# A change to a kernel

A Trainium2 kernel in Tile. Each change is traced through the code before it is run; then its result is given, and at the end why.

## The inputs

From the reference program:

~~~python
kernel_name = 'mk_seq_preln_d2_jaxref_r8_7c1e3d'
~~~

The reference program's inputs, by name, type and shape:

~~~text
L0_attn_x: float32 [8, 512, 256]
L0_attn_Wq: float32 [256, 256]
L0_attn_Wk: float32 [256, 64]
L0_attn_Wv: float32 [256, 64]
L0_attn_Wo: float32 [256, 256]
L0_ffn_router_w: float32 [32, 256]
L0_ffn_w_gate: float32 [32, 256, 96]
L0_ffn_w_up: float32 [32, 256, 96]
L0_ffn_w_down: float32 [32, 96, 256]
L1_attn_w_qkv: float32 [256, 768]
L1_attn_b_qkv: float32 [768]
L1_attn_w_out: float32 [256, 256]
L1_attn_b_out: float32 [256]
L1_ffn_gate_w: float32 [16, 256]
L1_ffn_w1: float32 [16, 176, 256]
L1_ffn_w2: float32 [16, 256, 176]
L1_ffn_w3: float32 [16, 176, 256]
L1_ffn_sw1: float32 [352, 256]
L1_ffn_sw2: float32 [256, 352]
L1_ffn_sw3: float32 [352, 256]
~~~

## The kernel

This version passes the check below. Parts that the changes do not touch are left out, as marked.

~~~python
from contextlib import ExitStack
import concourse.bass as bass
import concourse.tile as tile
from concourse import mybir
from concourse._compat import with_exitstack
F32 = mybir.dt.float32
BF16 = mybir.dt.bfloat16
I32 = mybir.dt.int32
U32 = mybir.dt.uint32
AF = mybir.ActivationFunctionType
ALU = mybir.AluOpType
AX = mybir.AxisListType
ENG = mybir.EngineType
P = 128
NB, T, D = 8, 512, 256
NT = T // P
ND = D // P
H, HKV, DH = 16, 4, 16
NG = 4
NCK = H // NG
# ... lines 21 to 27 left out
SPLIT = (4, 6)
# ... lines 29 to 60 left out
BANKS = [[0], [1, 3], [2]]
QOFF = {0: (0, 0), 1: (1, 0), 3: (1, 3 * P), 2: (2, 0)}
NGAP = NCK * len(BANKS)
LEAST = (0.0, 1.6, 1.2)
SUM_LO, SUM_HI = 1e-20, 1e30
def segments(n, inner, width):
    out, at, end = [], n * P, min((n + 1) * P, width)
    while at < end:
        e = at // inner
        stop = min(end, (e + 1) * inner)
        out.append((e, at - n * P, stop - n * P))
        at = stop
# ... lines 73 to 88 left out
):
    nc = tc.nc
    PSUM = bass.MemoryType.PSUM
    cpool = ctx.enter_context(tc.tile_pool(name="const", bufs=1, reuse_waits="tile"))
    xpool = ctx.enter_context(tc.tile_pool(name="x", bufs=1, reuse_waits="tile"))
    gpool = ctx.enter_context(tc.tile_pool(name="gate_up", bufs=1, reuse_waits="tile"))
    rpool = ctx.enter_context(tc.tile_pool(name="routes", bufs=NB, reuse_waits="tile"))
# ... lines 96 to 102 left out
    nc.gpsimd.affine_select(
        out=upper16, in_=ones16, pattern=[[1, P]], compare_op=ALU.is_gt, fill=0.0, base=0, channel_multiplier=-1
# ... lines 105 to 114 left out
    nc.gpsimd.affine_select(
        out=causal, in_=ones16, pattern=[[1, P]], compare_op=ALU.is_ge, fill=0.0, base=0, channel_multiplier=-1
# ... lines 117 to 126 left out
    x_after = [drp.tile([NB, P, NT * D], F32, tag=f"x_after{n}", name=f"x_after{n}") for n in range(2)]
# ... lines 128 to 168 left out
    bias1 = cpool.tile([P, BBW], F32, tag="bias1", name="bias1")
    nc.sync.dma_start(out=bias1, in_=b1)
    tpool = ctx.enter_context(tc.tile_pool(name="tiles", bufs=1, reuse_waits="tile"))
    class Layer:
        def __init__(self, n, part, seqs, n_e, k, gu):
            self.n, self.part, self.seqs, self.n_e, self.k, self.gu = n, part, seqs, n_e, k, gu
            self.name = f"{n}{part}"
            self.w_r = rw[:, : ND * E0] if n == 0 else rw[:, ND * E0 :]
            self.cap = len(seqs) * T + P
            self.most_tiles = len(seqs) * T * k // P + n_e
            self.n_tiles = len(seqs) * T * k // P + n_e // 2 + (6 if n_e > 16 else 4)
            name = self.name
            self.width = D + n_e
            self.xg = drp.tile([n_e * self.cap + P, self.width], F32, tag=f"xg{name}", name=f"xg{name}")
            self.yg = drp.tile([self.most_tiles * P, D], F32, tag=f"yg{name}", name=f"yg{name}")
            self.slab = cpool.tile([P, n_e], F32, tag=f"slab{name}", name=f"slab{name}")
            nc.gpsimd.iota(
                self.slab, [[self.cap, n_e]], base=1, channel_multiplier=0, allow_small_or_imprecise_dtypes=True
            )
            self.next = cpool.tile([P, n_e], F32, tag=f"next{name}", name=f"next{name}")
            nc.vector.tensor_copy(self.next, self.slab)
            self.shift = cpool.tile([P, n_e], F32, tag=f"shift{name}", name=f"shift{name}")
            def routes(what, width, dtype):
                return {
                    b: rpool.tile([P, NT, width], dtype, tag=f"{what}{n}", name=f"{what}{n}_{b}") for b in seqs
                }
            self.keys, self.chosen = routes("key", n_e, F32), routes("chosen", n_e, BF16)
        def tiles(self, again):
            return self.most_tiles if again else self.n_tiles
        def group(self, again):
            return f"{'again' if again else 'rows'}{self.name}"
    lays, fines = [], []
    for n, (n_e, k, gu) in enumerate(((E0, K0, GU0), (E1, K1, GU1))):
        parts = (range(SPLIT[n]), range(SPLIT[n], NB))
        lays.append([Layer(n, part, seqs, n_e, k, gu) for part, seqs in enumerate(parts)])
        fine = cpool.tile([P, NCK * NT * NG], F32, tag=f"fine{n}", name=f"fine{n}")
        nc.gpsimd.memset(fine, 1.0)
        fines.append(fine)
    most = max(lay.most_tiles for both in lays for lay in both)
    overs = cpool.tile([1, 4], F32, tag="overs", name="overs")
    numbers = tpool.tile([P, most + 1], F32, tag="numbers", name="numbers")
    nc.gpsimd.iota(numbers, [[1, most + 1]], base=0, channel_multiplier=0, allow_small_or_imprecise_dtypes=True)
    firsts = tpool.tile([1, most], F32, tag="firsts", name="firsts")
    nc.vector.tensor_scalar(firsts, numbers[:1, :most], float(P), None, ALU.mult)
    def lay_of(n, b):
        return lays[n][b >= SPLIT[n]]
    def inverse_root(var, lnp, name):
        v = lnp.tile([P, NT], F32, tag="v", name=f"v_{name}")
        nc.vector.tensor_scalar(v, var, LN_EPS, None, ALU.add)
        bits = lnp.tile([P, NT], I32, tag="bits", name=f"bits_{name}")
        nc.vector.tensor_scalar(bits, v.bitcast(I32), 1, None, ALU.arith_shift_right)
        r = lnp.tile([P, NT], F32, tag="rstd", name=f"rstd_{name}")
        nc.vector.tensor_scalar(r.bitcast(I32), bits, -1.0, float(0x5F3759DF), ALU.mult, ALU.add)
        w = lnp.tile([P, NT], F32, tag="w", name=f"w_{name}")
        for _ in range(3):
            nc.vector.scalar_tensor_tensor(w, r, -0.5, r, ALU.mult, ALU.mult)
            nc.vector.tensor_tensor(w, w, v, ALU.mult)
            nc.vector.scalar_tensor_tensor(r, w, 1.5, r, ALU.add, ALU.mult)
        return r
    def layernorm(x, lnp, name, tag="xn", bufs=1, spare=0, behind=None):
        stats = lnp.tile([P, NT, 6], F32, tag="stats", name=f"stats_{name}")
        mv = lnp.tile([P, NT, 2], F32, tag="mv", name=f"mv_{name}")
        for t in range(NT):
            with tc.issue_after(behind) if behind else ExitStack():
                nc.vector.bn_stats(out=stats[:, t, :], in_=x[:, t, :])
            nc.vector.bn_aggr(out=mv[:, t, :], in_=stats[:, t, :])
        rstd = inverse_root(mv[:, :, 1], lnp, name)
        xn = lnp.tile([P, NT, D + spare], F32, tag=tag, name=f"xn_{name}", bufs=bufs)
        for t in range(NT):
            nc.vector.tensor_scalar(
# ... lines 239 to 247 stand in the diff
            tr = bank(f"xT_{name}_{c}")
            for t in range(NT):
                nc.tensor.transpose(tr[:, t * P : (t + 1) * P], xn[:, t, c * P : (c + 1) * P], ident)
            nc.scalar.copy(xT[:, c, :], tr)
            yield 0.5
        yield -0.6
        return xT
    def ffn_parts(smp, bank):
        def route(n, b, xn, xT, name, again):
            lay = lay_of(n, b)
            n_e, k, group = lay.n_e, lay.k, lay.group(again)
            lg = bank(f"lg_{name}")[:, : NT * n_e].rearrange("p (t e) -> p t e", t=NT)
            for t in range(NT):
                for c in range(ND):
                    nc.tensor.matmul(
                        lg[:, t, :], xT[:, c, t * P : (t + 1) * P], lay.w_r[:, c * n_e : (c + 1) * n_e],
                        start=(c == 0), stop=(c == ND - 1),
                    )
            yield 1.9
            top = smp.tile([P, NT], F32, tag="top", name=f"top_{name}")
            nc.vector.tensor_reduce(top, lg, AX.X, ALU.max)
            spare = 0 if k == 8 else 8
            ev = smp.tile([P, NT, n_e + spare], F32, tag="ev", name=f"ev_{name}")
            if spare:
                nc.vector.memset(ev, -1.0)
            pe = ev[:, :, :n_e]
            nc.vector.tensor_tensor(pe, lg, top.unsqueeze(2).to_broadcast([P, NT, n_e]), ALU.subtract)
            nc.scalar.activation(pe, pe, AF.Exp)
            yield -0.4
            best = smp.tile([P, NT, 8], F32, tag="best", name=f"best_{name}")
            rest = smp.tile([P, NT, n_e + spare], F32, tag="rest", name=f"rest_{name}")
            for t in range(NT):
                nc.vector.max(out=best[:, t, :], in_=pe[:, t, :])
            if spare:
                nc.vector.memset(best[:, :, k:], -1.0)
            for t in range(NT):
                nc.vector.match_replace(
                    out=rest[:, t, :], in_to_replace=best[:, t, :], in_values=ev[:, t, :], imm_value=-2.0
                )
            yield -0.4
            chosen = lay.chosen[b]
            nc.vector.tensor_scalar(chosen, rest[:, :, :n_e], -1.5, None, ALU.is_lt)
            wt = xn[:, :, D : D + n_e]
            nc.vector.tensor_tensor(wt, pe, chosen, ALU.mult)
            den = smp.tile([P, NT], F32, tag="den", name=f"den_{name}")
            nc.vector.tensor_reduce(den, wt if k == K0 else pe, AX.X, ALU.add)
            nc.vector.reciprocal(den, den)
            nc.vector.tensor_tensor(wt, wt, den.unsqueeze(2).to_broadcast([P, NT, n_e]), ALU.mult)
            before = smp.tile([P, NT, n_e], BF16, tag="before", name=f"before_{name}")
            nc.vector.tensor_copy(before[:, 0, :], chosen[:, 0, :])
            for t in range(1, NT):
                nc.vector.tensor_tensor(before[:, t, :], before[:, t - 1, :], chosen[:, t, :], ALU.add)
            yield -0.4
            rk = bank(f"rk_{name}")[:, : (NT + 1) * n_e].rearrange("p (t e) -> p t e", e=n_e)
            for t in range(NT + 1):
                if t < NT:
                    nc.tensor.matmul(rk[:, t, :], upper16, chosen[:, t, :], start=True, stop=(t == 0))
                if t > 0:
                    nc.tensor.matmul(rk[:, t, :], ones16, before[:, t - 1, :], start=(t == NT), stop=True)
            key = lay.keys[b]
            nc.vector.tensor_tensor(
                key, rk[:, :NT, :], lay.next.unsqueeze(1).to_broadcast([P, NT, n_e]), ALU.add
            )
            nc.vector.tensor_tensor(lay.next, lay.next, rk[:, NT, :], ALU.add)
            nc.vector.tensor_tensor(key, key, chosen, ALU.mult)
            keys = smp.tile([P, NT, 8], F32, tag="keys", name=f"keys_{name}")
            for t in range(NT):
                nc.vector.max(out=keys[:, t, :], in_=key[:, t, :])
            rows = rpool.tile([P, NT, k], U32, tag=f"rows{n}", name=f"rows_{name}", bufs=4)
            nc.vector.tensor_scalar(rows, keys[:, :, :k], -1.0, 0.0, ALU.add, ALU.max)
# ... lines 318 to 326 left out
        def shared(w, xT, x, name):
            hs = smp.tile([P, NS, T], F32, tag="hs", name=f"hs_{name}", bufs=1)
            for n in range(NS):
                rows = min(P, IS1 - n * P)
                g, u = bank(f"sg_{name}_{n}"), bank(f"su_{name}_{n}")
                for o, base in ((g, 0), (u, ND * P)):
                    for c in range(ND):
                        at = base + c * P
                        nc.tensor.matmul(
                            o[:rows, :], w[:, n, at : at + rows], xT[:, c, :], start=(c == 0), stop=(c == ND - 1)
# ... lines 337 to 355 left out
    def general_parts(awp, lnp, atp, ptp, smp, bank, vbias1=None):
# ... lines 357 to 366 left out
        def project(w, lo, step, xn, name):
            o = bank(name)
            for c in range(ND):
                at = c * step + lo
                nc.tensor.matmul(o, w[:, at : at + P], xn[:, c, :], start=(c == 0), stop=(c == ND - 1))
            return o
        def project_v(w, lo, step, xn, name):
            o = bank(name).rearrange("p (t f) -> p t f", t=NT)
            for t in range(NT):
                for c in range(ND):
                    at = c * step + lo
                    nc.tensor.matmul(
                        o[:, t, :], xn[:, c, t * P : (t + 1) * P], w[:, at : at + P],
# ... lines 380 to 465 left out
        def attention0(b, w):
            x, name = xs[b], f"a0_{b}"
            xn = yield from turned(layernorm(x, lnp, name), lnp, bank, name)
# ... lines 469 to 488 left out
            for c in range(NCK):
# ... lines 490 to 496 left out
                yield from attend(qT, kT, v1, oT[:, c, :], f"{name}_{c}")
            project_out(w["o"], oT, x, name)
            yield
        def attention1(b, w):
            x, name = xs[b], f"a1_{b}"
            xn = yield from turned(layernorm(x, lnp, name), lnp, bank, name)
            bq, bk = (bias1[:, lo:hi] for lo, hi in (BB["q"], BB["k"]))
            oT = atp.tile([P, NCK, T], F32, tag="oT", name=f"oT_{name}", bufs=1)
            for c in range(NCK):
# ... lines 506 to 515 left out
                yield from attend(qT, kT, v1, oT[:, c, :], f"{name}_{c}", w["strict"])
# ... lines 517 to 519 left out
    class Attention:
        def __init__(self, n, late, ptp, ps, bank, wo, masked=None):
            self.n, self.fine, self.late, self.ptp, self.ps, self.bank, self.wo = n, fines[n], late, ptp, ps, bank, wo
            self.heads, self.otok, self.rec = {}, {}, {}
            self.last = None
            self.masked = masked
        def scores(self, b, c, n, probs):
            js, name = BANKS[n], f"a{self.n}_{b}_{c}_{n}"
# ... lines 528 to 530 left out
            for j in js:
                at = QOFF[j][1]
                for g in range(NG):
                    r = slice(32 * g, 32 * g + 32)
                    nc.tensor.matmul(
                        st[:, g, at : at + T - j * P], kT[r, j * P : (j + 1) * P], qT[r, j * P :],
# ... lines 537 to 541 left out
        def mask(self, n, probs):
            for j in BANKS[n]:
                d = probs[n][:, :, QOFF[j][1] : QOFF[j][1] + P]
                self.masked = nc.vector.tensor_tensor(
                    d, d, causal.unsqueeze(1).to_broadcast([P, NG, P]), ALU.mult
                ).ins
        def products(self, b, c, probs):
            late, name = self.late, f"a{self.n}_{b}_{c}"
            o = self.ps.tile([P, T], F32, tag="o", name=f"o_{name}", bufs=1)
            v1, v_at = self.heads[b](c)[2:]
            for step, j in enumerate((0, 1, 3, 2)):
                n, at = QOFF[j]
                for g in range(NG):
                    nc.tensor.matmul(
                        o[32 * g : 32 * g + 32, j * P :], v1[:, j, v_at + g * (DH + 1) :][:, :32],
                        probs[n][:, g, at : at + T - j * P], start=(step == 0), stop=(step == NT - 1),
                    )
            self.osb = late.tile([P, T], F32, tag="osb", name=f"osb_{name}", bufs=1)
            nc.scalar.copy(self.osb, o)
        def normalize(self, b, c, probs):
            late, name = self.late, f"a{self.n}_{b}_{c}"
            if c == 0:
                self.otok[b] = late.tile([P, NT, NCK, NG, DH], F32, tag="otok", name=f"otok_{name}", bufs=1)
                self.rec[b] = late.tile([P, NCK, NT, NG], F32, tag="rec", name=f"rec_{name}", bufs=2)
            ot = self.bank(f"ot_{name}")
            for t in range(NT):
                nc.tensor.transpose(ot[:, t * P : (t + 1) * P], self.osb[:, t * P : (t + 1) * P], ident)
            ot = ot.rearrange("p (t g d) -> p t g d", t=NT, g=NG)
            rec = self.rec[b][:, c, :, :]
            nc.vector.reciprocal(rec, ot[:, :, :, ONE])
            nc.vector.tensor_tensor(
                self.otok[b][:, :, c, :, :], ot[:, :, :, :DH],
                rec.unsqueeze(3).to_broadcast([P, NT, NG, DH]), ALU.mult,
            )
        def steps(self, b):
            for c in range(NCK):
                probs = {}
                for n in range(len(BANKS)):
                    self.scores(b, c, n, probs)
                    if self.last:
                        (self.products, self.normalize, lambda *_: None)[n](*self.last)
                    yield
                    self.mask(n, probs)
                self.last = (b, c, probs)
        def flush(self):
            self.products(*self.last)
            self.normalize(*self.last)
        def output(self, b, x):
            fine, name = self.fine, f"a{self.n}_{b}"
            recs = self.rec[b].rearrange("p c t g -> p (c t g)")
            nc.vector.scalar_tensor_tensor(fine, recs, 1.0 / SUM_HI, fine, ALU.is_ge, ALU.mult)
            nc.vector.scalar_tensor_tensor(fine, recs, 1.0 / SUM_LO, fine, ALU.is_le, ALU.mult)
            oT = self.late.tile([P, ND, T], F32, tag="oT", name=f"oT_{name}", bufs=1)
            flat = self.otok[b].rearrange("p t c g d -> p t (c g d)")
            for k in range(ND):
                tr = self.bank(f"oT_{name}_{k}")
                for t in range(NT):
                    nc.tensor.transpose(tr[:, t * P : (t + 1) * P], flat[:, t, k * P : (k + 1) * P], ident)
                nc.scalar.copy(oT[:, k, :], tr)
                yield 0.5
            yield -1.0
            for h in range(NT // 2):
                y = self.bank(f"y_{name}_{h}").rearrange("p (t d) -> p t d", t=2)
                for i in range(2):
                    t = 2 * h + i
                    for k in range(ND):
                        nc.tensor.matmul(
                            y[:, i, :], oT[:, k, t * P : (t + 1) * P], self.wo[:, k, :],
                            start=(k == 0), stop=(k == ND - 1),
                        )
                nc.vector.tensor_tensor(x[:, 2 * h : 2 * h + 2, :], x[:, 2 * h : 2 * h + 2, :], y, ALU.add)
                yield 1.75
    class Fill:
# ... lines 615 to 631 stand in the diff
            return max(cost, 0.0)
    def pipeline(att, before, after, t_before, t_after, share, ahead=None):
        def finish(b):
            yield from att.output(b, xs[b])
# ... lines 636 to 665 stand in the diff
    def load_out(pool, src, cols, load):
        wo = pool.tile([P, ND, D], F32, tag="wo", name="wo")
        lo, _ = cols["o"]
        for c in range(NCK):
            load(
                wo[c % 2 * 64 : c % 2 * 64 + 64, c // 2, :],
                src[:, lo + c * D : lo + (c + 1) * D].rearrange("(g r) f -> g r f", g=NG)[:, :DH, :],
            )
        return wo
    def v_tiles(pool, n, heads, engine):
        tiles = []
        for i in range(n):
            v1 = pool.tile([P, NT, heads * (DH + 1) + 32 - DH - 1], F32, tag="v1", name=f"v1_{i}", bufs=n)
            engine.memset(v1, 1.0)
            tiles.append(v1)
        return tiles
    def v_heads(v1, t, heads):
        return v1[:, t, : heads * (DH + 1)].rearrange("p (h d) -> p h d", d=DH + 1)[:, :, :DH]
    def fast0(awp, lnp, atp, late, ptp, ps, bank):
        ahead = {0: read_x(0, lnp)}
        wq = awp.tile([P, ND, D + 2 * HKV * DH], F32, tag="wqkv", name="wqkv0")
        lo, hi = A0["q"]
        q_in = lnp.tile([P, hi - lo], F32, tag="xT", name="q_in")
        nc.scalar.dma_start(out=q_in, in_=a0[:, lo:hi])
        q_in = q_in.rearrange("p (k m s g r) -> p k m s g r", k=ND, m=2, s=2, g=NG)
        for k in range(ND):
            q_out = wq[:, k, :D].rearrange("p (m g s d) -> p m g s d", m=2, g=NG, s=2)
            for s in range(2):
                nc.vector.tensor_copy(q_out[:, :, :, s, :], q_in[:, k, :, s, :, :DH])
        for n, which in enumerate("kv"):
            lo, hi = A0[which]
            kv_in = awp.tile([P, ND, NG, 32], F32, tag="kv_in", name=f"{which}_in", bufs=1)
            nc.scalar.dma_start(out=kv_in.rearrange("p k g r -> p (k g r)"), in_=a0[:, lo:hi])
            at = D + n * HKV * DH
            nc.vector.tensor_copy(
                wq[:, :, at : at + HKV * DH].rearrange("p k (g d) -> p k g d", g=HKV), kv_in[:, :, :, :DH]
            )
        wo = load_out(late, a0, A0, nc.sync.dma_start)
        turn = []
        for which in ("cos", "sin"):
            lo, hi = A0[which]
            f = awp.tile([DH, T], F32, tag="turnf", name=f"{which}f", bufs=1)
            nc.scalar.dma_start(out=f, in_=a0[:DH, lo:hi])
            tr = bank(f"{which}t")[:, : NT * DH].rearrange("p (t d) -> p t d", t=NT)
            for t in range(NT):
                nc.tensor.transpose(tr[:, t, :], f[:, t * P : (t + 1) * P], ident[:DH, :DH])
            w = awp.tile([P, NT, DH], F32, tag=which, name=f"{which}0")
            nc.vector.tensor_copy(w, tr)
            turn.append(w)
        cos, sin = turn
        v1s = v_tiles(awp, 2, NG, nc.gpsimd)
        n_h = H + HKV
        hf = DH // 2
        att = Attention(0, late, ptp, ps, bank, wo)
        def before(b):
            name = f"a0_{b}"
            yield from load_x(b, lnp, bank, ahead.pop(b))
            if b + 1 < NB:
# ... lines 724 to 730 stand in the diff
            kr = atp.tile([P, NT, NG, 2, DH], F32, tag="kr", name=f"kr_{name}", bufs=1)
            for t in range(NT):
                tok = bank(f"qkv_{name}_{t}")
                for k in range(ND):
                    nc.tensor.matmul(
                        tok[:, : D + 2 * HKV * DH], xn[:, k, t * P : (t + 1) * P], wq[:, k, :],
                        start=(k == 0), stop=(k == ND - 1),
                    )
                qk = tok[:, : n_h * DH].rearrange("p (h d) -> p h d", d=DH)
                a = atp.tile([P, n_h, DH], F32, tag="rota", name=f"rota_{name}_{t}")
                r = atp.tile([P, n_h, DH], F32, tag="rotb", name=f"rotb_{name}_{t}")
                nc.vector.tensor_tensor(a, qk, cos[:, t, :].unsqueeze(1).to_broadcast([P, n_h, DH]), ALU.mult)
                nc.vector.tensor_tensor(
                    r[:, :, :hf], qk[:, :, hf:], sin[:, t, :hf].unsqueeze(1).to_broadcast([P, n_h, hf]), ALU.mult
                )
                nc.vector.tensor_tensor(
                    r[:, :, hf:], qk[:, :, :hf], sin[:, t, hf:].unsqueeze(1).to_broadcast([P, n_h, hf]), ALU.mult
                )
                nc.vector.tensor_tensor(
                    qr[:, t, :].rearrange("p (h d) -> p h d", d=DH), a[:, :H, :], r[:, :H, :], ALU.add
                )
                shape = [P, HKV, 2, DH]
                nc.vector.tensor_tensor(
                    kr[:, t, :, :, :], a[:, H:, :].unsqueeze(2).to_broadcast(shape),
                    r[:, H:, :].unsqueeze(2).to_broadcast(shape), ALU.add,
                )
                nc.vector.tensor_copy(
                    v_heads(v1, t, NG), tok[:, n_h * DH :][:, : HKV * DH].rearrange("p (g d) -> p g d", g=HKV)
                )
                yield 1.4
            qT = atp.tile([P, 2, T], F32, tag="qT", name=f"qT_{name}")
            for m in range(2):
                tr = bank(f"qT_{name}_{m}")
                for t in range(NT):
                    nc.tensor.transpose(tr[:, t * P : (t + 1) * P], qr[:, t, m * P : (m + 1) * P], ident)
                nc.scalar.copy(qT[:, m, :], tr)
                yield 0.5
            kT = atp.tile([P, 2, T], F32, tag="kT", name=f"kT_{name}")
            tr = bank(f"kT_{name}")
            for t in range(NT):
                nc.tensor.transpose(
                    tr[:, t * P : (t + 1) * P], kr[:, t, :, :, :].rearrange("p g s d -> p (g s d)"), ident
                )
            nc.scalar.activation(kT[:, 0, :], tr, AF.Copy, scale=half[:, 0:1])
            nc.vector.tensor_scalar(kT[:, 1, :], tr, half[:, 1:2], None, ALU.mult)
            att.heads[b] = lambda c: (qT[:, c // 2, :], kT[:, c % 2, :], v1, 0)
            yield 0.5
        return att, before
    def weights1(pool):
        w, loads = {}, []
        def load(out, in_):
            loads.append((out, in_))
        for which in "qk":
            w[which] = pool.tile([P, ND, 2, P], F32, tag=f"w{which}", name=f"w{which}1")
            lo, hi = A1[which]
            w_in = a1[:, lo:hi].rearrange("p (k m s g d) -> p k m s g d", k=ND, m=2, s=2, g=NG)
            w_out = w[which].rearrange("p k m (g s d) -> p k m g s d", g=NG, s=2)
            for k in range(ND):
                for m in range(2):
                    for s in range(2):
                        load(w_out[:, k, m, :, s, :], w_in[:, k, m, s, :, :DH])
        w["v"] = wv = pool.tile([P, ND, D], F32, tag="wv", name="wv1")
        lo, hi = A1["v"]
        for k in range(ND):
            load(
                wv[:, k, :].rearrange("p (h d) -> p h d", d=DH),
                a1[:, lo + k * NCK * P : lo + (k + 1) * NCK * P].rearrange("p (h r) -> p h r", h=H)[:, :, :DH],
            )
        w["o"] = load_out(pool, a1, A1, load)
        w["vb"] = vb = pool.tile([P, H, DH], F32, tag="vb", name="vb")
        load(vb, vb1.rearrange("o (h r) -> o h r", h=H)[:, :, :DH].to_broadcast([P, H, DH]))
# ... lines 802 to 806 left out
    def fast1(w, v1s, lnp, atp, late, ptp, ps, bank, last):
        wv, wo, vb, ob, qkb = (w[n] for n in ("v", "o", "vb", "ob", "qkb"))
        att = Attention(1, late, ptp, ps, bank, wo, last)
        def before(b):
            x, name = xs[b], f"a1_{b}"
            xn = layernorm(x, lnp, name, behind=att.masked)
            yield from free()
            xn = yield from turned(xn, lnp, bank, name)
# ... lines 815 to 832 left out
            for m in range(2):
# ... lines 834 to 836 left out
                qT.append(atp.tile([P, T], F32, tag="qT", name=f"qT_{name}_{m}", bufs=3))
# ... lines 838 to 842 left out
                kT.append(atp.tile([P, 2, T], F32, tag="kT", name=f"kT_{name}_{m}", bufs=3))
# ... lines 844 to 850 left out
            att.heads[b] = lambda c: (qT[c // 2], kT[c // 2][:, c % 2, :], v1, c * NG * (DH + 1))
        return att, before
    def tables(lay, small, bank, again, beside=None):
# ... lines 854 to 857 left out
        nc.vector.tensor_tensor(count, lay.next, lay.slab, ALU.subtract)
        ends = small.tile([1, n_e], I32, tag="ends", name=f"ends_{name}", bufs=1)
        nc.vector.tensor_scalar(ends, lay.next[:1, :], -1.0, None, ALU.add)
# ... lines 861 to 873 left out
        first = upto_first[:, P : P + n_e]
        nc.tensor.matmul(first, ntb[:n_e, :], upper[:n_e, :n_e], start=True, stop=True)
        yield 0.5
        nc.vector.tensor_copy(nt[:n_e, 2:3], upto_first[:n_e, 0:1])
        nc.vector.tensor_scalar(lay.shift, first, float(P), 1.0, ALU.mult, ALU.add)
# ... lines 879 to 900 left out
        for lo in range(0, n_e, 8):
            with tc.issue_after(beside.load) if beside else ExitStack():
# ... lines 903 to 906 left out
                at = [bass.ds(end, P) for end in v] + ([slice(n_e * lay.cap, None)] if lo == 0 else [])
                for rows in at:
# ... lines 909 to 912 left out
    class Beside:
        def __init__(self, *items):
# ... lines 915 to 918 left out
            self.last = None
        def add(self, first, last, steps, work):
            self.items.append([first, last, steps, iter(work), 0])
        def step(self, s):
            for item in self.items:
                first, last, steps, work, done = item
                while done < steps * (s + 1 - first) // (last - first):
                    next(work, None)
                    done += 1
                item[4] = done
        def finish(self):
            for item in self.items:
                drain(item[3])
    def experts(n, gu, dn, mp, ps, again, beside):
# ... lines 933 to 940 left out
        def registers(lay, i):
# ... lines 942 to 945 left out
            at = [
                nc.values_load_multi_w_load_instructions(
                    lay.offi[0:1, j, i : min(i + RB, lay.tiles(again))], engines=[eng], min_val=0, max_val=(lay.n_e - 1) * step,
                    skip_runtime_bounds_check_because="an expert's number is at most the last one's",
# ... lines 950 to 952 left out
            for j, (row, *off) in enumerate(zip(v, *at)):
# ... lines 954 to 973 left out
        def gate_up(lay, i):
# ... lines 975 to 977 left out
            if n == 0:
                whole = ps.tile([P, 2, 2 * inner], F32, tag="gu", name=f"gu_{name}_{part}_{i}")
                gus = [whole[:, 0, :], whole[:, 1, :]]
# ... lines 981 to 987 left out
            for j in range(2):
                at = offs[part, i + j][0]
                for c in range(ND):
                    nc.tensor.matmul(
                        gus[j], xT[:, j, c, :], gu[:, bass.ds(at + c * 2 * inner, 2 * inner)],
# ... lines 993 to 997 left out
            if n == 0:
                nc.scalar.activation(h, whole[:, :, :inner], AF.Silu)
# ... lines 1000 to 1002 left out
        def turn_h(lay, i):
# ... lines 1004 to 1010 left out
            beside.last = nc.vector.tensor_copy(hT[: chunks[0][1]], hp[: chunks[0][1]]).ins
            made["hT", part, i] = hT
        def down(lay, i):
# ... lines 1014 to 1016 left out
            for j in range(2):
                at = offs[part, i + j][1]
                for q, (lo, n_in) in enumerate(chunks):
                    nc.tensor.matmul(
                        y[:, j, :], hT[:n_in, q, j, :], dn[:n_in, bass.ds(at + q * D, D)],
# ... lines 1022 to 1027 left out
        with tc.manual_schedule(engines={ENG.PE}):
# ... lines 1029 to 1033 left out
            beside.finish()
# ... lines 1035 to 1063 left out
    def load_gate_up(w, src, inner, routed, part=0, parts=1):
        for n, lo, hi, e, at in list(pieces(inner, routed))[part::parts]:
            for g in range(2):
                out_ = w[:, e * 4 * inner : (e + 1) * 4 * inner].rearrange("p (c g i) -> p g c i", c=ND, g=2)
                in_ = src[n][:, : 2 * ND * P].rearrange("p (g c i) -> p g c i", c=ND, g=2)
                nc.sync.dma_start(out=out_[:, g, :, at : at + hi - lo], in_=in_[:, g, :, lo:hi])
    def load_down(w, src, inner, routed):
        chunks = -(-inner // P)
        width = inner // chunks
        for n, lo, hi, e, at in pieces(inner, routed):
            while lo < hi:
                q, r = at // width, at % width
# ... lines 1076 to 1078 left out
                lo, at = lo + rows, at + rows
# ... lines 1080 to 1094 left out
    def results(seqs, gat, op, ps, again="", behind=lambda: None):
# ... lines 1096 to 1103 left out
        yield from begin(seqs[0])
        for b, after in zip(seqs, [*seqs[1:], None]):
            if after is not None:
                yield from begin(after)
            for i, g in enumerate(made.pop(b)):
                for lo in range(0, NT, 2):
                    with tc.issue_after(behind()) if behind() else ExitStack():
# ... lines 1111 to 1123 left out
    def drain(part):
        for _ in part:
            pass
# ... lines 1127 to 1142 left out
        nc.vector.tensor_tensor(bad, out_of, over, ALU.add)
        return bad
    def pools(s, n, general):
        names = {"probs": 4, "att": 2, "attn_w": 1, "late": 1, "small": 2, "ln": 2}
        made = {k: s.enter_context(tc.tile_pool(name=f"{k}{n}{'g' * general}", bufs=v, reuse_waits="tile")) for k, v in names.items()}
        made["ps"] = s.enter_context(tc.tile_pool(name=f"ps_a{n}{'g' * general}", bufs=1, space=PSUM, reuse_waits="tile"))
        return [made[k] for k in ("attn_w", "ln", "att", "late", "probs", "small", "ps")]
    def all_experts(n, gw, gat, again=False, weights=()):
        g = "g" * again
        with ExitStack() as s:
            dwp = s.enter_context(tc.tile_pool(name=f"down{n}{g}", bufs=1, reuse_waits="tile"))
            mp = s.enter_context(tc.tile_pool(name=f"moe{n}{g}", bufs=3, reuse_waits="tile"))
            small = s.enter_context(tc.tile_pool(name=f"tables{n}{g}", bufs=1, reuse_waits="tile"))
            ps = s.enter_context(tc.tile_pool(name=f"ps_m{n}{g}", bufs=2, space=PSUM, reuse_waits="tile"))
            inner, chunks, src, routed = (I0, 1, f0, N0) if n == 0 else (I1, ND1, f1, N1R)
            dw = dwp.tile([P, lays[n][0].n_e * chunks * D], F32, tag="dw", name=f"dw{n}{g}")
            load_down(dw, src, inner, routed)
            def bank(name):
                return ps.tile([P, T], F32, tag="y", name=name)
            def x_in_ring():
                for b in range(SPLIT[0]):
                    fetch_x(b, x_after[0], f"a1{g}")
                yield
                for b in range(SPLIT[0]):
                    yield from gathers(0, b, gat, g)
            def x_kept():
                with tc.issue_after(beside.load):
                    keep_x(NB - 1, x_after[n])
                yield
            def weights_loaded():
                for o, i in weights:
                    with tc.issue_after(beside.load):
                        nc.sync.dma_start(out=o, in_=i)
                    yield
            first, second = (lay.tiles(again) // 2 for lay in lays[n])
            done = first + 8
            end = first + second + 6
            beside = Beside()
            beside.add(2, min(34, first - 4), 6 + lays[n][1].n_e // 8, tables(lays[n][1], small, bank, again, beside))
            if not again:
                beside.add(8, 9, 1, x_kept())
            beside.add(
                first // 2, end, len(weights), weights_loaded(),
            )
            if n == 0:
                beside.add(done, end, SPLIT[0] * 16 + 1, x_in_ring())
            else:
                beside.add(
                    done, end, SPLIT[1] * 8, results(range(SPLIT[1]), gat, gat, ps, g, lambda: beside.last)
                )
            experts(n, gw, dw, mp, ps, again, beside)
            return beside.last
    PARTS = 4
    with ExitStack() as s:
        awp, lnp, atp, late, ptp, smp, ps = pools(s, 0, False)
        bank = banks(ps, 3)
        att, before = fast0(awp, lnp, atp, late, ptp, ps, bank)
        route, _ = ffn_parts(smp, bank)
        gw0 = gpool.tile([P, E0 * GU0], F32, tag="gu", name="gw0")
        def after0(b):
            name = f"f0_{b}"
            kept = keep_x(b, x_after[0]) if b < NB - 1 else None
            xn = layernorm(xs[b], lnp, name, "xn_rows", 2, E0)
            yield from free()
            xT = yield from turned(xn, lnp, bank, name)
            yield from route(0, b, xn, xT, name, False)
            if b < PARTS:
                with tc.issue_after(kept):
                    load_gate_up(gw0, f0, I0, N0, b, PARTS)
            if b == 1:
                yield from biases1(smp, bank)
# ... lines 1214 to 1220 stand in the diff
        gat = s1.enter_context(tc.tile_pool(name="gather", bufs=1, reuse_waits="tile"))
        w1, loads1 = weights1(wp1)
        last = all_experts(0, gw0, gat, weights=loads1)
        with ExitStack() as s:
            awp, lnp, atp, late, ptp, smp, ps = pools(s, 1, False)
            v1s = v_tiles(awp, 2, H, nc.vector)
            bank = banks(ps, 3)
            att, before = fast1(w1, v1s, lnp, atp, late, ptp, ps, bank, last)
            route, shared = ffn_parts(smp, bank)
            gw1 = gpool.tile([P, E1 * GU1], F32, tag="gu", name="gw1")
            def ahead1(b):
                if b >= SPLIT[0]:
                    fetched = fetch_x(b, x_after[0], "a1")
                    with tc.issue_after(fetched):
                        load_gate_up(gw1, f1, I1, N1R, b - SPLIT[0], NB - SPLIT[0])
                    yield
                    yield from gathers(0, b, gat)
            def after1(b):
                name = f"f1_{b}"
                xn = layernorm(xs[b], lnp, name, "xn_rows", 1, E1)
                yield from free()
                xT = yield from turned(xn, lnp, bank, name)
                routed, beside = route(1, b, xn, xT, name, False), shared(w1["s"], xT, xs[b], name)
                for made in (routed, beside, routed, routed, beside, routed, routed):
                    yield next(made)
                drain(routed)
                yield from beside
                if b < NB - 1:
                    keep_x(b, x_after[1])
# ... lines 1250 to 1256 stand in the diff
        with ExitStack() as s:
            gat = s.enter_context(tc.tile_pool(name=f"gather1{again}", bufs=1, reuse_waits="tile"))
            all_experts(1, gw, gat, bool(again))
            ps = s.enter_context(tc.tile_pool(name=f"ps_out{again}", bufs=1, space=PSUM, reuse_waits="tile"))
            drain(results(range(SPLIT[1], NB), gat, gat, ps, again))
    last_part(gw1)
    bad = redo(out_of)
    def general0():
        with ExitStack() as s:
            awp, lnp, atp, late, ptp, smp, ps = pools(s, 0, True)
            bank = banks(ps, 8)
            w0 = load_attn(awp, a0, A0, A0W, 0)
            attention0, _ = general_parts(awp, lnp, atp, ptp, smp, bank)
            route, _ = ffn_parts(smp, bank)
            for lay in lays[0]:
                nc.vector.tensor_copy(lay.next, lay.slab)
            def all_of(b, name):
                yield from load_x(b, lnp, bank)
                yield from attention0(b, w0)
                keep_x(b, x_after[0])
                xn = layernorm(xs[b], lnp, name, "xn_rows", 1, E0)
                xT = yield from turned(xn, lnp, bank, name)
                yield from route(0, b, xn, xT, name, True)
            for b in range(NB):
                drain(all_of(b, f"f0g_{b}"))
            drain(tables(lays[0][0], smp, bank, True))
    def general1(gat):
        with ExitStack() as s:
            awp, lnp, atp, late, ptp, smp, ps = pools(s, 1, True)
            bank = banks(ps, 8)
            w = load_attn(awp, a1, A1, A1W, 1)
            vbias1 = awp.tile([P, NCK * P], F32, tag="vbias1", name="vbias1")
            nc.sync.dma_start(out=vbias1, in_=vb1.to_broadcast([P, NCK * P]))
            for m in range(ND):
                lo, _ = BB["o"]
                nc.sync.dma_start(
                    out=w["o"][ONE : ONE + 1, m * P : (m + 1) * P],
                    in_=b1[:, lo + m : lo + m + 1].rearrange("p o -> o p"),
                )
            sw1 = awp.tile([P, NS, 2 * ND * P + D], F32, tag="sw1", name="sw1g")
            for n in range(NS):
                nc.sync.dma_start(out=sw1[:, n, :], in_=f1[N1R // P + n])
            _, attention1 = general_parts(awp, lnp, atp, ptp, smp, bank, vbias1)
            route, shared = ffn_parts(smp, bank)
            for lay in lays[1]:
                nc.vector.tensor_copy(lay.next, lay.slab)
            def all_of(b, name):
                if b >= SPLIT[0]:
                    fetch_x(b, x_after[0], "a1g")
                    drain(gathers(0, b, gat, "g"))
                yield from attention1(b, w)
                xn = layernorm(xs[b], lnp, name, "xn_rows", 1, E1)
                xT = yield from turned(xn, lnp, bank, name)
                yield from route(1, b, xn, xT, name, True)
                yield from shared(sw1, xT, xs[b], name)
                keep_x(b, x_after[1])
            for b in range(NB):
                drain(all_of(b, f"f1g_{b}"))
            drain(tables(lays[1][0], smp, bank, True))
    v = nc.values_load(
        bad[0:1, 0:1], min_val=0, max_val=P + 4,
        skip_runtime_bounds_check_because="it counts partitions that are not fine, and parts that needed more tiles",
    )
    with tc.If(v != 0):
        with ExitStack() as s:
            gat = s.enter_context(tc.tile_pool(name="gatherg", bufs=1, reuse_waits="tile"))
            general0()
            gw = gpool.tile([P, E0 * GU0], F32, tag="gu", name="gw0g")
            load_gate_up(gw, f0, I0, N0)
            all_experts(0, gw, gat, True)
            general1(gat)
# ... lines 1328 to 1385 left out
def kernel(**inputs):
    import numpy as np
    import concourse.bacc as _bacc
    from concourse.bass_utils import run_bass_kernel_spmd as _run
# ... lines 1390 to 1436 left out
    x = i["L0_attn_x"].reshape(NB, T, ND, P).transpose(0, 3, 2, 1)
# ... lines 1438 to 1451 left out
    args = [
        nc.dram_tensor(k, v.shape, mybir.dt.from_np(v.dtype), kind="ExternalInput").ap()
        for k, v in arrays.items()
    ]
    args.append(nc.dram_tensor("out_0_dram", (NB, P, ND, T), F32, kind="ExternalOutput").ap())
# ... lines 1457 to 1460 left out
    return np.ascontiguousarray(y.transpose(0, 3, 2, 1).reshape(NB, T, D))
~~~

## The check

Each version is built for the chip and then run in the instruction-level simulator with its race detector on. The run must end, and the outputs must be finite and agree with the reference within bounds. A version can fail by a data race, a semaphore race, a deadlock, NaN or inf, wrong values, a read of memory that it has not written, or a refusal by the build. The simulator fills memory that was never written with NaN and refuses most reads of bytes that still belong to an earlier tile. Tile gives a tile its slot at its first write; tiles of one tag take their slots in the order in which the code first writes them, while other ready work may be reordered; a deadlock over slots is found when the kernel is built.

## Change 1, to the kernel above

~~~diff
--- before.py
+++ after.py
@@ -239,9 +239,9 @@
                 xn[:, t, :D], x[:, t, :], mv[:, t, 0:1], rstd[:, t : t + 1], ALU.subtract, ALU.mult
             )
         return xn
-    def free(pause=0.55):
+    def free():
         for _ in range(4):
-            yield -pause
+            yield -0.75
     def turned(xn, lnp, bank, name):
         xT = lnp.tile([P, ND, T], F32, tag="xT", name=f"xT_{name}")
         for c in range(ND):
@@ -615,17 +615,22 @@
         def __init__(self, part, total, share, first, last):
             self.part, self.total, self.first, self.last = part, total, first, last
             whole = sum(share[k % len(BANKS)] for k in range(first, last + 1))
-            self.share = [s / whole for s in share]
+            self.share = [total * s / whole for s in share]
+            self.gap = -1
             self.at = self.due = 0.0
             self.waits = False
-        def gap(self, k):
-            self.due += self.total * self.share[k % len(BANKS)] * (self.first <= k <= self.last)
+        def pass_gap(self, n):
+            self.gap += 1
+            if self.gap >= self.first:
+                self.due += self.share[n]
         def behind(self):
-            return (self.due - self.at) / self.total if self.part else -1.0
+            return (self.due - self.at) / self.total
+        def able(self):
+            return self.part and self.gap >= self.first and (self.behind() > 0.0 or not self.waits)
         def make(self):
             cost = next(self.part, None)
             if cost is None:
-                self.part = None
+                self.part = ()
                 return 0.0
             self.waits = cost < 0.0
             self.at += abs(cost)
@@ -636,30 +641,32 @@
             yield from after(b)
         with tc.manual_schedule(engines={ENG.PE}):
             drain(before(0))
+            fills = []
             for b in range(NB):
-                fills = []
                 if b:
-                    fills.append(Fill(finish(b - 1), t_after(b - 1), share, 2, NGAP - 1))
+                    last = NGAP + 1 if b + 1 < NB else NGAP - 1
+                    fills.append(Fill(finish(b - 1), t_after(b - 1), share, 2, last))
                 if b + 1 < NB:
                     fills.append(Fill(before(b + 1), t_before, share, 0, NGAP - 2))
                 early = ahead(b + 3) if ahead and b + 3 < NB else iter(())
                 for k, _ in enumerate(att.steps(b)):
                     filled = 0.0
                     for fill in fills:
-                        fill.gap(k)
+                        fill.pass_gap(k % len(BANKS))
                     while True:
-                        able = [f for f in fills if f.part and k >= f.first and (f.behind() > 0.0 or not f.waits)]
+                        able = [f for f in fills if f.able()]
                         if not able:
                             break
                         fill = max(able, key=lambda f: f.behind())
                         if fill.behind() <= 0.0 and filled >= LEAST[k % len(BANKS)]:
                             break
                         filled += fill.make()
-                    next(early, None)
-                    next(early, None)
-                for fill in fills:
-                    if fill.part:
+                    for fill in [f for f in fills if f.gap > f.last]:
                         drain(fill.part)
+                        fills.remove(fill)
+                    if k > 1:
+                        next(early, None)
+                        next(early, None)
                 drain(early)
             att.flush()
             drain(finish(NB - 1))
@@ -724,7 +731,7 @@
                 ahead[b + 1] = read_x(b + 1, lnp)
             x = xs[b]
             xn = layernorm(x, lnp, name)
-            yield from free(0.75)
+            yield from free()
             xn = yield from turned(xn, lnp, bank, name)
             v1 = v1s[b % 2]
             qr = atp.tile([P, NT, D], F32, tag="qr", name=f"qr_{name}", bufs=1)
@@ -1214,7 +1221,7 @@
             if b == SPLIT[0] - 1:
                 yield from tables(lays[0][0], smp, bank, False)
         pipeline(
-            att, before, after0, 12.7, lambda b: 12.7 + (b == 1) + 5.0 * (b == SPLIT[0] - 1), (0.05, 0.55, 0.4)
+            att, before, after0, 12.7, lambda b: 13.5 + (b == 1) + 5.0 * (b == SPLIT[0] - 1), (0.05, 0.55, 0.4)
         )
     with ExitStack() as s1:
         wp1 = s1.enter_context(tc.tile_pool(name="attn_w1", bufs=1, reuse_waits="tile"))
@@ -1250,7 +1257,7 @@
                 if b == SPLIT[1] - 1:
                     yield from tables(lays[1][0], smp, bank, False)
             pipeline(
-                att, before, after1, 14.3, lambda b: 28.4 + 4.0 * (b == SPLIT[1] - 1), (0.25, 0.42, 0.33), ahead1
+                att, before, after1, 15.1, lambda b: 29.2 + 4.0 * (b == SPLIT[1] - 1), (0.25, 0.42, 0.33), ahead1
             )
             out_of = not_fine(bank)
     def last_part(gw, again=""):
~~~

### Trace

1. The hunks, in the diff's order:
- `free`: four yields of -0.75 instead of -0.55. No memory.
- `Fill`: each fill keeps its own `gap` counter, scales `share` by `total`, gains `able`, and marks exhaustion with `()`.
- `pipeline`: `fills` outlives one `b`. A finish fill gets `last = NGAP + 1` except at `b = 7`. The drain after each sequence becomes a drain when `f.gap > f.last`. `early` advances only for `k > 1`. Affected by order: the `ps` banks and tags `xT`, `xn_rows`, `otok`, `oT`, `rec`, `hs`, and the `xs` tiles.
- `before` of layer 0: `free(0.75)` becomes `free()`, the same value.
- Totals: 13.5 replaces 12.7, 15.1 replaces 14.3, and 29.2 replaces 28.4.

2. Python mechanics. `NGAP = NCK * len(BANKS)` is 4 × 3 = 12. `gap` starts at -1, so the first `pass_gap` makes it 0. `able` returns `()` once `make` finds the part exhausted, and that is falsy. `drain(())` does nothing. Removal iterates over a fresh list, `[f for f in fills if f.gap > f.last]`, so no element is skipped. The call passes `k % len(BANKS)`, within the three shares. Closed.

3. Is `before(b + 1)` complete before `att.steps(b + 1)` uses `att.heads[b + 1]`? Its `last` is 10. At k = 11 its gap is 11, so 11 > 10 and `drain(fill.part)` runs in that trip. The heads are assigned and the q, k and v tiles are emitted before the next sequence. `drain(before(0))` covers the first. Closed by the drain at k = 11.

4. A middle finish fill, `finish(2)`, is created at b = 3. Its gap is 11 at the end of b = 3, 12 and 13 at k = 0 and 1 of b = 4, and 14 at k = 2, where it is drained. `finish(3)` has `first = 2`, so both are able in that trip. Could the overlap hold a one-buffer tile in a circle?

In layer 0, `finish(3)` has total 13.5 + 5.0 = 18.5, and `whole` over 2..13 is 0.4 + 3 + 0.05 + 0.55 = 4.0. Its due at k = 2 is 1.85. It makes 0.5, 0.5 and the pause 1.0, reaching 2.0. For an ordinary 13.5 the due is 1.35, with the same stop at 2.0. In layer 1, 29.2 × 0.33 / 4.0 is 2.41, so one 1.75 follows, to 3.75; for 33.2 the due is 2.74, with the same stop. The next `layernorm` comes only after the second 1.75. So `xn_rows`, with one buffer in layer 1, is not requested before the old fill is drained. The overlap closes for that tag.

5. `otok` has one buffer. `normalize(b, 0)` allocates it at k = 4, since `steps` runs products at n = 0 and normalize at n = 1 for the preceding chunk. No circle over `otok` forms if `output(b - 1)` has issued its transposes of the old `otok` by then, because PE order is manual. Step 4 shows that both transpose groups are issued at k = 2: the loop cannot break while this fill has `behind() > 0.0`, whichever fill is served first. The last chunk of `b - 1` is normalized at k = 1, before `first = 2`. `rec` has two buffers and is read at the start of output. Closed by `behind() > 0.0` at k = 2 and, for the last chunk, by `self.gap >= self.first`.

6. Does after(b - 1) still count rows before after(b) uses `lay.next`? The old part is drained at k = 2, while the new one has only reached output. The updates of `lay.next` keep their order. The tables of `b == SPLIT[n] - 1` are drained before the next sequence's route for the same reason. The extended fill for `finish(5)` is drained at k = 2 of b = 7. Closed.

7. `xs` now lives up to three gaps longer. `early` for b + 3 could reuse a tile still needed by the old finish. The new code places `next(early)` after the drain and under `if k > 1`. At k = 2 the old finish is therefore fully emitted first. Twenty advances remain, and `drain(early)` finishes the rest. The ring size is in left-out lines, but the delay keeps early fetches behind the extended work.

8. `xT` and the three rotating banks can have users interleaved from two finishes and one `before`. The transposed copies in `turned` are emitted before each yield. The `lg` readers come after `yield 1.9`, but they depend on matmuls already issued, not on later PE work. At k = 0 and 1 the new `before` passes four pauses of 0.75 before `turned`; two `lnp` slots hold its `xT` and the older finish's. No printed line shows a circle. The bodies of `banks` and `shared` are partly left out.

9. The last finish fill needs care. At b = 7 `finish(6)` has `last = 11`, and its gap at k = 11 is 11. `11 > 11` is false, so the new drain never takes it. After the loop come only `drain(early)`, `att.flush()` and `drain(finish(NB - 1))`. Can the tail of `finish(6)` be dropped?

It must be exhausted by `make` at k = 11. `due` is then the whole total up to rounding, because `whole` sums 2..11. If the costs add up to less than the total, `behind() > 0.0` stays true until `next` returns None, and the loop exhausts it.

10. Costs in layer 0: output 0.5 + 0.5 + 1.0 + 1.75 + 1.75 = 5.5; free 3.0; turned 1.6; the printed part of route 1.9 + 3 × 0.4 = 3.1. The sum is 13.2 against 13.5. `after1` takes five values from `routed`, so one further yield stands in left-out lines. Up to about 0.3 it fits; at equality the outcome depends on rounding, and code after that yield may be nothing.

11. Layer 1 needs the cost of `shared`, which is left out, against 29.2. After its last yield `keep_x(6, x_after[1])` remains. If `at` reaches `due` first and `filled` is at least `LEAST[2]` = 1.2, that store would be lost and never-written DRAM could be read. The increase from 28.4 to 29.2 is exactly four times 0.2, matching `free`, so the slack of the old total is preserved. The printed lines do not show the costs exceeding it.

12. Weighing: the ordering risks close, with the extended finish drained before conflicting reuse and before `early`. The riskiest place is the undrained `finish(6)` at b = 7, completed only by `self.behind() > 0.0` at k = 11. The printed costs, 13.2 of 13.5, leave room; the remaining costs are unseen. No certain fault follows, so the forecast is a narrow pass, with missing DRAM data turning to NaN as the main alternative.

Verdict before the run: it passes the check (chance of passing: 54 in 100).

### Result

The version produced NaN or inf.

~~~text
NonfiniteError: x_after1_94 has 131072 nan elements, 100%
~~~

## Trying a fix

Steps 9 and 11 found this fault. The message's `x_after1` is the DRAM tile of layer 1; its 131072 elements, P × NT × D, are one whole sequence, read unwritten, likely sequence 6. The suffix 94 names no sequence. A repair can exhaust `finish(6)` before `att.flush()`, whatever the estimated costs.

~~~diff
--- before.py
+++ after.py
@@ -669,4 +669,6 @@
                         next(early, None)
                 drain(early)
+            for fill in fills:
+                drain(fill.part)
             att.flush()
             drain(finish(NB - 1))
~~~

After b = 7 only `finish(6)` can remain in `fills`, so the new loop emits its tail, including `keep_x(6, x_after[1])`, before the flush. An exhausted part is `()` and drains to nothing. The old code drained at this same point, so no tile or bank is added. Earlier fills keep their overlap. What remains is a second fault from that overlap, in bank or `xs` reuse or a race, which the NaN hid. Chance of passing: 84 in 100.

The patched version passed the check.

The pass confirms that the lost tail of `finish(6)` was the fault, and with it sequence 6, since no other fill is left for the added loop to drain; the patched version was not run on a chip. The patch cures it: the missing instructions are emitted again. It gives up nothing that the change set out to do, since fills of earlier sequences still run past the end of their `b`.

## Why change 1 failed

Rule, from the code: a generator's tail runs only on a further `next`, and for `b` = 6 `keep_x(b, x_after[1])` stands behind the last yield of `after1`. The kernel above called `drain(fill.part)` for every unfinished fill after each sequence, which protected this store. A chip would be harmed too: the store is absent from the program, so it would read stale DRAM.

The trace in hindsight. Step 9 found the exact hole, `11 > 11`, and steps 11 and 12 then closed it on a budget argument. Step 11 says the rise to 29.2 is "exactly four times 0.2", so "the slack of the old total is preserved". The 0.8 is right, but it shows only that slack did not shrink; it never showed that any existed. The old kernel needed none. Totals such as `t_after` are pacing weights there, not completion guarantees.

The printed lines showed this: `make` learns that a part is over only through a further `next`, and the loop can stop as soon as `due` is met. Step 10's rounding edge and its "may be nothing" concern layer 0, where the end of `route` is left out; in layer 1 `after1` prints the code behind the last yield, and step 11 named it and the way in which it would be lost. Step 12's "13.2 of 13.5, leave room" counts layer 0 only, without the yield in left-out lines, and says nothing about layer 1, where the store stands. The recounted 13.2 and 4.0 are right.

Step 8's four pauses at k = 0 and 1 hold in layer 1, where 15.1 × 0.67 / 3.67 makes 2.76 due, but not in layer 0, where 12.7 × 0.6 / 3.6 makes 2.12 due and at most three pauses of 0.75 pass; this has no part in the fault. The steps on overlap name no second fault, and the patched version passed with that overlap kept.

To carry over. When a change replaces an unconditional drain of paced generators by a conditional one, take the last trip by hand and check that every generator is resumed past its last yield without relying on estimated costs, especially where a store stands there.
